# A change to a kernel

A Trainium2 kernel in Tile. Each change is traced through the code before it is run; then its result is given, and at the end why.

## The inputs

The reference program's inputs, by name, type and shape:

~~~text
x: float32 [32, 64, 256]
cond_1024: float32 [32, 256]
L0_cond_W: float32 [256, 512]
L0_cond_b: float32 [256]
L0_cond_alpha: float32 [256]
L0_ffn_W_A: float32 [8, 64, 256]
L0_ffn_W_B: float32 [8, 512, 64]
L0_ffn_W_up: float32 [8, 512, 256]
L0_ffn_W_down: float32 [8, 256, 512]
L1_cond_Wx: float32 [256, 256]
L1_cond_Wh: float32 [256, 256]
L1_cond_b: float32 [256]
L1_ffn_w1: float32 [1024, 256]
L1_ffn_w2: float32 [256, 1024]
~~~

## The kernel

This version passes the check below.

~~~python
from contextlib import ExitStack
import concourse.bass as bass
import concourse.tile as tile
from concourse import mybir
from concourse._compat import with_exitstack
from concourse.masks import make_identity
F32 = mybir.dt.float32
BF = mybir.dt.bfloat16
I32 = mybir.dt.int32
U32 = mybir.dt.uint32
AF = mybir.ActivationFunctionType
ALU = mybir.AluOpType
AX = mybir.AxisListType
PSUM = bass.MemoryType.PSUM
DRAM = bass.MemoryType.DRAM
SP = mybir.EngineType.SP
P = 128
B, T, D = 32, 64, 256
KC = D // P
TB = 256
NB = B * T // TB
NS = TB // B
TT = TB // P
E, R, F = 8, 64, 512
FC = F // P
REG = B * T
NT = (2 * B * T - E) // P + E
ROWS = E * REG + E * P
FC_R = 512
WBC = F // 2
WAC = KC * P
HID = 1024
HC = HID // P
EPS = 1e-5
MAGIC = 1.5 * 2.0**23
@with_exitstack
def two_layer_kernel(
    ctx: ExitStack,
    tc: tile.TileContext,
    x_tok: bass.AP,
    x_t: bass.AP,
    cond_t: bass.AP,
    w_c: bass.AP,
    b_c: bass.AP,
    alpha: bass.AP,
    w_a: bass.AP,
    w_b: bass.AP,
    w_up: bass.AP,
    w_dn: bass.AP,
    w_x: bass.AP,
    w_h: bass.AP,
    b_h: bass.AP,
    w1: bass.AP,
    w2: bass.AP,
    out: bass.AP,
):
    nc = tc.nc
    const = ctx.enter_context(tc.tile_pool(name="const", bufs=1))
    keep = ctx.enter_context(tc.tile_pool(name="keep", bufs=1))
    blk = ctx.enter_context(tc.tile_pool(name="blk", bufs=3))
    work = ctx.enter_context(tc.tile_pool(name="work", bufs=3))
    small = ctx.enter_context(tc.tile_pool(name="small", bufs=4))
    wts_p = ctx.enter_context(tc.tile_pool(name="wts_p", bufs=3))
    dram = ctx.enter_context(tc.tile_pool(name="dram", bufs=1, space=DRAM))
    ps_s = ctx.enter_context(tc.tile_pool(name="ps_s", bufs=1, space=PSUM))
    ps_g = ctx.enter_context(tc.tile_pool(name="ps_g", bufs=1, space=PSUM))
    ps_u = ctx.enter_context(tc.tile_pool(name="ps_u", bufs=1, space=PSUM))
    ps_m = ctx.enter_context(tc.tile_pool(name="ps_m", bufs=4, space=PSUM))
    def load(ap, tag, eng=None):
        t = const.tile(list(ap.shape), F32, tag=tag, name=tag)
        (eng or nc.sync).dma_start(out=t, in_=ap)
        return t
    xT, xtok = {}, {}
    def load_xT(k):
        xT[k] = blk.tile([P, KC, TB], F32, tag="xT", name=f"xT{k}")
        nc.sync.dma_start(out=xT[k], in_=x_t[:, k])
    wc = load(w_c, "wc")
    load_xT(0)
    condT = load(cond_t, "condT", nc.gpsimd)
    bc = load(b_c, "bc", nc.gpsimd)
    al = load(alpha, "al", nc.gpsimd)
    load_xT(1)
    wa = load(w_a, "wa")
    wx = load(w_x, "wx")
    wh = load(w_h, "wh")
    bh = load(b_h, "bh")
    w1f = load(w1, "w1f")
    w2f = load(w2, "w2f")
    ident = const.tile([P, P], F32, tag="ident", name="ident")
    make_identity(nc, ident)
    ident_b = const.tile([P, P], BF, tag="identb", name="ident_b")
    nc.vector.tensor_copy(ident_b, ident)
    ones = const.tile([P, TB], F32, tag="ones", name="ones")
    nc.gpsimd.memset(ones, 1.0)
    ones_b = const.tile([P, P], BF, tag="onesb", name="ones_b")
    nc.gpsimd.memset(ones_b, 1.0)
    before_f = const.tile([P, P], F32, tag="before_f", name="before_f")
    nc.gpsimd.affine_select(
        out=before_f, in_=ones[:, 0:P], pattern=[[1, P]], compare_op=ALU.is_gt,
        fill=0.0, base=0, channel_multiplier=-1,
    )
    before = const.tile([P, P], BF, tag="before", name="before")
    nc.vector.tensor_copy(before, before_f)
    half = const.tile([P, 2], F32, tag="half", name="half")
    nc.gpsimd.memset(half, 0.5)
    eid = const.tile([P, E], F32, tag="eid", name="eid")
    ebase = const.tile([P, E], F32, tag="ebase", name="ebase")
    for e in range(E):
        nc.gpsimd.memset(eid[:, e : e + 1], float(e))
        nc.gpsimd.memset(ebase[:, e : e + 1], float(e * REG))
    tno = const.tile([1, NT], F32, tag="tno", name="tno")
    for i in range(NT):
        nc.gpsimd.memset(tno[:, i : i + 1], float(i))
    leak1 = const.tile([P, KC], F32, tag="leak1", name="leak1")
    nc.vector.tensor_scalar(leak1, al, -1.0, 1.0, ALU.mult, ALU.add)
    leak = const.tile([P, KC, B], F32, tag="leak", name="leak")
    nc.vector.tensor_copy(leak, leak1.unsqueeze(2).to_broadcast([P, KC, B]))
    xg_rows = dram.tile([ROWS, D], F32, tag="xg_rows", name="xg_rows")
    yg_rows = dram.tile([NT * P, D], F32, tag="yg_rows", name="yg_rows")
    zero = const.tile([P, FC_R // P * D], F32, tag="zero", name="zero")
    nc.vector.memset(zero, 0.0)
    parts = xg_rows[0 : E * REG, :].rearrange("(e c p r) d -> c p e (r d)", e=E, p=P, r=FC_R // P)
    clears = [
        nc.scalar.dma_start(
            out=parts[c], in_=zero.unsqueeze(1).to_broadcast([P, E, FC_R // P * D])
        )
        for c in range(REG // FC_R)
    ]
    for r0 in range(E * REG, ROWS, FC_R):
        nc.scalar.dma_start(
            out=xg_rows[r0 : r0 + FC_R, :].rearrange("(p r) d -> p (r d)", p=P), in_=zero
        )
    w_ab = dram.tile([E, P, WBC + WAC], F32, tag="w_ab", name="w_ab")
    for par in range(2):
        for h in range(2):
            nc.scalar.dma_start(
                out=w_ab[par::2, h * R : (h + 1) * R, 0:WBC].rearrange("q r f -> r q f"),
                in_=w_b[par * R : (par + 1) * R, :, h * WBC : (h + 1) * WBC],
            )
    for kc in range(KC):
        for h in range(2):
            c0 = WBC + kc * P + h * R
            nc.scalar.dma_start(
                out=w_ab[:, :, c0 : c0 + R].rearrange("e p r -> p e r"),
                in_=wa[:, kc, :].rearrange("p (e r) -> p e r", e=E),
            )
    hs, hs2 = {}, {}
    def prefill(pst, w, w0, bias, src):
        for c in range(KC):
            cols = slice(c * P, (c + 1) * P)
            nc.tensor.matmul(
                pst[:, c, :], bias[0:1, cols], ones[0:1, :],
                start=(c == 0), stop=False, skip_group_check=True,
            )
            for kc in range(KC):
                nc.tensor.matmul(
                    pst[:, c, :], w[:, w0 + kc, cols], src[:, kc, :],
                    start=False, stop=(kc == KC - 1), skip_group_check=True,
                )
    def recur(pst, w, hp, t):
        s = slice(t * B, (t + 1) * B)
        for c in range(KC):
            for kc in range(KC):
                nc.tensor.matmul(
                    pst[:, c, s], w[:, kc, c * P : (c + 1) * P], hp[:, kc, :],
                    start=False, stop=(kc == KC - 1), skip_group_check=True,
                )
    def scan1(k):
        pst = ps_s.tile([P, KC, TB], F32, tag="s1", name=f"s1_{k}")
        prefill(pst, wc, KC, bc, xT[k])
        hs[k] = blk.tile([P, KC, TB], F32, tag="hs", name=f"hs{k}")
        for t in range(NS):
            s = slice(t * B, (t + 1) * B)
            if t:
                hp = hs[k][:, :, (t - 1) * B : t * B]
            else:
                hp = hs[k - 1][:, :, TB - B : TB] if k else condT
            v = small.tile([P, KC, B], F32, tag="v", name="v")
            nc.gpsimd.tensor_tensor(v, hp, leak, ALU.mult)
            recur(pst, wc, hp, t)
            g = small.tile([P, KC, B], F32, tag="g", name="g")
            nc.scalar.activation(g, pst[:, :, s], AF.Sigmoid)
            gz = small.tile([P, KC, B], F32, tag="gz", name="gz")
            nc.vector.tensor_tensor(gz, g, xT[k][:, :, s], ALU.mult)
            pre = small.tile([P, KC, B], F32, tag="pre", name="pre")
            nc.vector.tensor_tensor(pre, gz, v, ALU.add)
            nc.scalar.activation(hs[k][:, :, s], pre, AF.Tanh)
            yield
    taken = keep.tile([P, E], BF, tag="taken", name="taken")
    nc.gpsimd.memset(taken, 0.0)
    sels = keep.tile([P, NB * TT, 2, E], F32, tag="sels", name="sels")
    slot_f = keep.tile([P, NB * TT, 2], F32, tag="slot_f", name="slot_f")
    wts = {}
    scatters = []
    def route(k):
        for tt in range(TT):
            n = k * TT + tt
            cols = slice(tt * P, (tt + 1) * P)
            pg = ps_m.tile([P, E * R], F32, tag="m", name="pg")
            for kc in range(KC):
                nc.tensor.matmul(
                    pg, hs[k][:, kc, cols], wa[:, kc, :],
                    start=(kc == 0), stop=(kc == KC - 1),
                )
            sq = work.tile([P, E, R], F32, tag="sq", name="sq", bufs=2)
            nc.scalar.activation(sq, pg.rearrange("p (e r) -> p e r", e=E), AF.Square)
            sc = small.tile([P, E], F32, tag="sc", name="sc")
            nc.vector.tensor_reduce(sc, sq, AX.X, ALU.add)
            yield
            pt = ps_m.tile([P, D], F32, tag="m", name="pth")
            for c in range(KC):
                nc.tensor.transpose(pt[:, c * P : (c + 1) * P], hs[k][:, c, cols], ident)
            htok = work.tile([P, D], F32, tag="htok", name="htok")
            nc.scalar.activation(htok, pt, AF.Copy)
            top = small.tile([P, E], F32, tag="top", name="top")
            nc.vector.max(top, sc)
            best = small.tile([P, E], U32, tag="best", name="best")
            nc.vector.max_index(best, top, sc)
            bestf = small.tile([P, 2], F32, tag="bestf", name="bestf")
            nc.vector.tensor_copy(bestf, best[:, 0:2])
            sel = sels[:, n]
            for i in range(2):
                nc.vector.tensor_scalar(sel[:, i, :], eid, bestf[:, i : i + 1], None, ALU.is_equal)
            both = small.tile([P, E], BF, tag="both", name="both")
            nc.vector.tensor_tensor(both, sel[:, 0, :], sel[:, 1, :], ALU.add)
            pr = ps_m.tile([P, E], F32, tag="m", name="prk")
            nc.tensor.matmul(pr, before, both, start=True, stop=False)
            nc.tensor.matmul(pr, ones_b, taken, start=False, stop=True)
            nc.vector.tensor_tensor(taken, taken, both, ALU.add)
            yield
            row = small.tile([P, E], F32, tag="row", name="row")
            nc.vector.tensor_tensor(row, pr, ebase, ALU.add)
            mine = small.tile([P, 2, E], F32, tag="mine", name="mine")
            for i in range(2):
                nc.vector.tensor_tensor(mine[:, i, :], sel[:, i, :], row, ALU.mult)
            nc.vector.tensor_reduce(slot_f[:, n], mine, AX.X, ALU.add)
            slot = small.tile([P, 2], I32, tag="slot", name="slot")
            nc.vector.tensor_copy(slot, slot_f[:, n])
            for i in range(2):
                s = nc.gpsimd.indirect_dma_start(
                    out=xg_rows[:, :],
                    out_offset=bass.IndirectOffsetOnAxis(ap=slot[:, i : i + 1], axis=0),
                    in_=htok[:, :], in_offset=None,
                    bounds_check=E * REG - 1, oob_is_err=True,
                )
                for other in scatters:
                    tc.declare_no_dep(s.ins, other.ins, reason="rows of their own")
                for c, other in enumerate(clears):
                    if c * FC_R >= (k + 1) * TB:
                        tc.declare_no_dep(s.ins, other.ins, reason="rows out of reach so far")
                scatters.append(s)
            root = small.tile([P, 2], F32, tag="root", name="root")
            nc.gpsimd.tensor_tensor(root, top[:, 0:2], half, ALU.pow)
            dif = small.tile([P, 2], F32, tag="dif", name="dif")
            nc.vector.tensor_tensor(dif[:, 0:1], root[:, 0:1], root[:, 1:2], ALU.subtract)
            nc.vector.tensor_tensor(dif[:, 1:2], root[:, 1:2], root[:, 0:1], ALU.subtract)
            wts[n] = keep.tile([P, 2], F32, tag=f"wts{n}", name=f"wts{n}")
            nc.scalar.activation(wts[n], dif, AF.Sigmoid)
            yield
    table = keep.tile([1, 2, NT], I32, tag="table", name="table")
    yrow = keep.tile([P, NB * TT, 2], I32, tag="yrow", name="yrow")
    def make_table():
        pc = ps_m.tile([P, E], F32, tag="m", name="pc")
        nc.tensor.matmul(pc, ones_b, taken, start=True, stop=True)
        te = small.tile([P, E], F32, tag="te", name="te")
        nc.vector.tensor_scalar(te, pc, 1.0 / P, 0.5 - 0.5 / P, ALU.mult, ALU.add)
        nc.vector.tensor_scalar(te, te, MAGIC, -MAGIC, ALU.add, ALU.add)
        cum = small.tile([P, E], F32, tag="cum", name="cum")
        nc.vector.tensor_tensor_scan(cum, ones[:, 0:E], te, 0.0, ALU.mult, ALU.add)
        step = small.tile([1, E], F32, tag="step", name="step")
        nc.vector.tensor_scalar(step, te[0:1, :], -float(P), float(REG), ALU.mult, ALU.add)
        past = small.tile([1, NT, E], F32, tag="past", name="past")
        nc.vector.tensor_tensor(
            past, cum[0:1, :].unsqueeze(1).to_broadcast([1, NT, E]),
            tno.unsqueeze(2).to_broadcast([1, NT, E]), ALU.is_le,
        )
        tab = small.tile([1, 2, NT], F32, tag="tab", name="tab")
        nc.vector.tensor_reduce(tab[:, 0, :], past, AX.X, ALU.add)
        nc.vector.tensor_tensor(past, past, step.unsqueeze(1).to_broadcast([1, NT, E]), ALU.mult)
        nc.vector.tensor_reduce(tab[:, 1, :], past, AX.X, ALU.add)
        nc.vector.scalar_tensor_tensor(
            tab[:, 1, :], tno, float(P), tab[:, 1, :], ALU.mult, ALU.add
        )
        nc.vector.tensor_scalar(tab[:, 0, :], tab[:, 0, :], float(E - 1), None, ALU.min)
        nc.vector.tensor_copy(table, tab)
        gap = small.tile([P, E], F32, tag="gap", name="gap")
        nc.vector.tensor_tensor(gap, cum, te, ALU.subtract)
        nc.vector.scalar_tensor_tensor(gap, gap, float(P), ebase, ALU.mult, ALU.subtract)
        shift = small.tile([P, NB * TT * 2, E], F32, tag="shift", name="shift", bufs=1)
        nc.vector.tensor_tensor(
            shift, sels.rearrange("p n i e -> p (n i) e"),
            gap.unsqueeze(1).to_broadcast([P, NB * TT * 2, E]), ALU.mult,
        )
        moved = small.tile([P, NB * TT * 2], F32, tag="moved", name="moved", bufs=1)
        nc.vector.tensor_reduce(moved, shift, AX.X, ALU.add)
        nc.vector.tensor_tensor(
            yrow.rearrange("p n i -> p (n i)"), moved,
            slot_f.rearrange("p n i -> p (n i)"), ALU.add,
        )
    wab, wue, wde, xg, xgT, ghT, aT, ys = {}, {}, {}, {}, {}, {}, {}, {}
    def t_load(i):
        e_i = nc.values_load(
            table[0:1, 0, i : i + 1], [SP], min_val=0, max_val=E - 1,
            skip_runtime_bounds_check_because="held to E - 1 when the table is made",
        )
        r_i = nc.values_load(
            table[0:1, 1, i : i + 1], [SP], min_val=0, max_val=ROWS - P,
            skip_runtime_bounds_check_because="tiles start in a region or in the spare one",
        )
        xg[i] = work.tile([P, D], F32, tag="xg", name=f"xg{i}")
        nc.sync.dma_start(out=xg[i], in_=xg_rows[bass.ds(r_i, P), :])
        wab[i] = wts_p.tile([P, WBC + WAC], F32, tag="wab", name=f"wab{i}")
        nc.sync.dma_start(out=wab[i], in_=w_ab[bass.ds(e_i, 1)].rearrange("o p c -> (o p) c"))
        wue[i] = wts_p.tile([P, KC, F], F32, tag="wue", name=f"wue{i}")
        nc.sync.dma_start(out=wue[i], in_=w_up[:, bass.ds(e_i, 1)].rearrange("p o k f -> p (o k) f"))
        wde[i] = wts_p.tile([P, FC, D], F32, tag="wde", name=f"wde{i}")
        nc.sync.dma_start(out=wde[i], in_=w_dn[:, bass.ds(e_i, 1)].rearrange("p o c d -> p (o c) d"))
    def t_turn(i):
        pt = ps_m.tile([P, KC, P], F32, tag="m", name="ptx")
        for c in range(KC):
            nc.tensor.transpose(pt[:, c, :], xg[i][:, c * P : (c + 1) * P], ident)
        xgT[i] = work.tile([P, KC, P], F32, tag="xgT", name=f"xgT{i}")
        nc.vector.tensor_copy(xgT[i], pt)
    def t_gh(i):
        pt = ps_m.tile([P, P], F32, tag="m", name="pgh")
        for kc in range(KC):
            nc.tensor.matmul(
                pt, wab[i][:, WBC + kc * P : WBC + (kc + 1) * P], xgT[i][:, kc, :],
                start=(kc == 0), stop=(kc == KC - 1),
            )
        ghT[i] = work.tile([P, P], F32, tag="ghT", name=f"ghT{i}")
        nc.vector.tensor_copy(ghT[i], pt)
    sls = {}
    def t_g(i):
        g = ps_g.tile([P, 2, F], F32, tag="g", name="g")
        for j in range(FC // 2):
            for h in range(2):
                rows = slice(h * R, (h + 1) * R)
                nc.tensor.matmul(
                    g[:, h, j * P : (j + 1) * P],
                    wab[i][rows, j * P : (j + 1) * P], ghT[i][rows, :],
                    start=True, stop=True,
                )
        gv = g[:, :, 0 : 2 * P]
        sg = work.tile([P, 2, 2 * P], F32, tag="sg", name="sg")
        nc.scalar.activation(sg, gv, AF.Sigmoid)
        sls[i] = work.tile([P, 2, 2 * P], F32, tag="sl", name="sl")
        nc.vector.tensor_tensor(sls[i], sg, gv, ALU.mult)
    def t_up(i):
        u = ps_u.tile([P, FC, P], F32, tag="u", name="u")
        for f in range(FC):
            for kc in range(KC):
                nc.tensor.matmul(
                    u[:, f, :], wue[i][:, kc, f * P : (f + 1) * P], xgT[i][:, kc, :],
                    start=(kc == 0), stop=(kc == KC - 1),
                )
            if f == 1:
                yield
        aT[i] = work.tile([P, FC, P], F32, tag="a", name=f"a{i}")
        nc.vector.tensor_tensor(
            aT[i], sls[i].rearrange("p h (j c) -> p (h j) c", c=P), u, ALU.mult
        )
    def t_down(i):
        y = ps_m.tile([P, D], F32, tag="m", name="y")
        for f in range(FC):
            nc.tensor.matmul(
                y, aT[i][:, f, :], wde[i][:, f, :],
                start=(f == 0), stop=(f == FC - 1),
            )
            if f == 1:
                yield
        ys[i] = work.tile([P, D], F32, tag="ys", name=f"ys{i}")
        nc.scalar.activation(ys[i], y, AF.Copy)
        nc.sync.dma_start(out=yg_rows[i * P : (i + 1) * P, :], in_=ys[i])
    def tiles(ns):
        ns = list(ns)
        for j in range(-2, len(ns) + 1):
            at = lambda d: ns[j + d] if 0 <= j + d < len(ns) else None
            if j == -2:
                t_load(ns[0])
                if len(ns) > 1:
                    t_load(ns[1])
            if at(0) is not None:
                t_g(at(0))
                yield
                yield from t_up(at(0))
                yield
            if at(1) is not None:
                t_gh(at(1))
            if at(2) is not None:
                if j + 2 > 1:
                    t_load(at(2))
                t_turn(at(2))
            yield
            if at(-1) is not None:
                yield from t_down(at(-1))
                yield
    acc = {}
    def combine(k):
        acc[k] = blk.tile([P, TT, D], F32, tag="acc", name=f"acc{k}")
        xk = blk.tile([P, TT, D], F32, tag="xtok", name=f"xtok{k}")
        nc.sync.dma_start(out=xk, in_=x_tok[:, k])
        for tt in range(TT):
            n = k * TT + tt
            for i in range(2):
                yi = work.tile([P, D], F32, tag=f"y{i}", name="yi")
                nc.gpsimd.indirect_dma_start(
                    out=yi[:, :], out_offset=None, in_=yg_rows[:, :],
                    in_offset=bass.IndirectOffsetOnAxis(ap=yrow[:, n, i : i + 1], axis=0),
                    bounds_check=NT * P - 1, oob_is_err=True,
                )
                nc.vector.scalar_tensor_tensor(
                    acc[k][:, tt, :], yi, wts[n][:, i : i + 1],
                    acc[k][:, tt, :] if i else xk[:, tt, :], ALU.mult, ALU.add,
                )
            yield
    def scan2(k):
        xn = work.tile([P, KC, TB], F32, tag="xn", name="xn", bufs=2)
        pt = ps_m.tile([P, KC, TB], F32, tag="m", name="pt")
        for c in range(KC):
            for tt in range(TT):
                nc.tensor.transpose(
                    pt[:, c, tt * P : (tt + 1) * P], acc[k][:, tt, c * P : (c + 1) * P], ident
                )
        nc.scalar.activation(xn, pt, AF.Copy)
        pst = ps_s.tile([P, KC, TB], F32, tag="s1", name=f"s2_{k}")
        prefill(pst, wx, 0, bh, xn)
        hs2[k] = blk.tile([P, KC, TB], F32, tag="hs", name=f"hs2_{k}")
        yield
        for t in range(NS):
            s = slice(t * B, (t + 1) * B)
            if t:
                hp = hs2[k][:, :, (t - 1) * B : t * B]
            else:
                hp = hs2[k - 1][:, :, TB - B : TB] if k else condT
            recur(pst, wh, hp, t)
            nc.scalar.activation(hs2[k][:, :, s], pst[:, :, s], AF.Tanh)
            yield
    wq, ws_ = {}, {}
    def quant_w(name, src):
        n1, n2 = src.shape[1], src.shape[2]
        part = small.tile([P, 1], F32, tag="part", name="part")
        nc.vector.tensor_reduce(part, src, AX.XY, ALU.add, apply_absolute_value=True)
        pm = ps_m.tile([P, 1], F32, tag="m", name="pm")
        nc.tensor.matmul(pm, ones[:, 0:P], part, start=True, stop=True)
        s = const.tile([P, 1], F32, tag=f"s_{name}", name=f"s_{name}")
        nc.vector.tensor_scalar(s, pm, 1.0 / (P * n1 * n2), EPS, ALU.mult, ALU.max)
        inv = small.tile([P, 1], F32, tag="inv", name="inv")
        nc.vector.reciprocal(inv, s)
        q = const.tile([P, n1, n2], BF, tag=f"q_{name}", name=f"q_{name}")
        nc.vector.tensor_scalar(src, src, inv, 1.0, ALU.mult, ALU.min)
        nc.vector.tensor_scalar(src, src, -1.0, MAGIC, ALU.max, ALU.add)
        nc.vector.tensor_scalar(q, src, -MAGIC, None, ALU.add)
        wq[name], ws_[name] = q, s
    def quant_x(src, n, s_w, tag):
        am = small.tile([P, 1], F32, tag=f"am{tag}", name="am")
        nc.vector.tensor_reduce(am, src, AX.X, ALU.max, apply_absolute_value=True)
        nc.vector.tensor_scalar(am, am, EPS, None, ALU.max)
        sc = small.tile([P, 1], F32, tag=f"qs{tag}", name="qs")
        nc.vector.reciprocal(sc, am)
        nc.vector.tensor_scalar(sc, sc, 127.0, None, ALU.mult)
        dq = small.tile([P, 1], F32, tag=f"dq{tag}", name="dq")
        nc.vector.tensor_scalar(dq, am, 1.0 / 127.0, s_w, ALU.mult, ALU.mult)
        r = work.tile([P, n], F32, tag=f"r{tag}", name="r", bufs=2)
        nc.vector.tensor_scalar(r, src, sc, MAGIC, ALU.mult, ALU.add)
        q = work.tile([P, n], BF, tag=f"q{tag}", name="q", bufs=2)
        nc.vector.tensor_scalar(q, r, -MAGIC, 127.0, ALU.add, ALU.min)
        return q, dq
    def turn(q, n, tag):
        pt = ps_m.tile([P, n, P], BF, tag="m", name="ptb")
        for c in range(n):
            nc.tensor.transpose(pt[:, c, :], q[:, c * P : (c + 1) * P], ident_b)
        qT = work.tile([P, n, P], BF, tag=f"qT{tag}", name="qT", bufs=2)
        nc.vector.tensor_scalar(qT, pt, -128.0, None, ALU.max)
        return qT
    def ffn2(k):
        q1T, dq1, h1 = [], [], []
        for tt in range(TT):
            pt = ps_m.tile([P, D], F32, tag="m", name="ph")
            for c in range(KC):
                nc.tensor.transpose(
                    pt[:, c * P : (c + 1) * P], hs2[k][:, c, tt * P : (tt + 1) * P], ident
                )
            q, dq = quant_x(pt, D, ws_["w1"], "a")
            dq1.append(dq)
            yield
            q1T.append(turn(q, KC, "a"))
            yield
        for tt in range(TT):
            h = work.tile([P, HID], F32, tag="h1", name="h1", bufs=2)
            for o in range(HID // 512):
                cols = slice(o * 512, (o + 1) * 512)
                pm = ps_m.tile([P, 512], F32, tag="m", name="pm1")
                for kc in range(KC):
                    nc.tensor.matmul(
                        pm, q1T[tt][:, kc, :], wq["w1"][:, kc, cols],
                        start=(kc == 0), stop=(kc == KC - 1),
                    )
                nc.scalar.activation(h[:, cols], pm, AF.Gelu, scale=dq1[tt])
            h1.append(h)
        yield
        for tt in range(TT):
            q, dq2 = quant_x(h1[tt], HID, ws_["w2"], "b")
            yield
            q2T = turn(q, HC, "b")
            yield
            po = ps_m.tile([P, D], F32, tag="m", name="po")
            for c in range(HC):
                nc.tensor.matmul(
                    po, q2T[:, c, :], wq["w2"][:, c, :],
                    start=(c == 0), stop=(c == HC - 1),
                )
            o = work.tile([P, D], F32, tag="o", name="o")
            nc.vector.scalar_tensor_tensor(o, po, dq2, acc[k][:, tt, :], ALU.mult, ALU.add)
            r0 = k * TB + tt * P
            nc.sync.dma_start(out=out[r0 : r0 + P, :], in_=o)
            yield
    def run(*gens):
        for g in gens:
            for _ in g:
                pass
    def weave(a, b):
        for _ in a:
            next(b, None)
        run(b)
    behind = iter(())
    for k in range(NB):
        if k + 2 < NB:
            load_xT(k + 2)
        weave(scan1(k), behind)
        behind = route(k)
    run(behind)
    make_table()
    quant_w("w1", w1f)
    quant_w("w2", w2f)
    run(tiles(range(NT)))
    run(combine(0))
    for k in range(NB + 1):
        ahead = iter(())
        if k < NB:
            ahead = scan2(k)
        if k + 1 < NB:
            run(combine(k + 1))
        behind = ffn2(k - 1) if k else iter(())
        weave(ahead, behind)
def _layouts(i):
    def split(a, n):
        return a.reshape(n, P, *a.shape[1:]).swapaxes(0, 1)
    xs = i["x"].transpose(1, 0, 2).reshape(B * T, D)
    return {
        "x_tok": xs.reshape(NB, TT, P, D).transpose(2, 0, 1, 3),
        "x_t": xs.reshape(NB, TB, KC, P).transpose(3, 0, 2, 1),
        "cond_t": split(i["cond_1024"].T, KC),
        "w_c": split(i["L0_cond_W"].T, 2 * KC),
        "b_c": i["L0_cond_b"].reshape(1, D),
        "alpha": i["L0_cond_alpha"].reshape(KC, P).T,
        "w_a": split(i["L0_ffn_W_A"].reshape(E * R, D).T, KC),
        "w_b": i["L0_ffn_W_B"].reshape(E // 2, 2, F, R).transpose(1, 3, 0, 2).reshape(P, E // 2, F),
        "w_up": i["L0_ffn_W_up"].reshape(E, F, KC, P).transpose(3, 0, 2, 1),
        "w_dn": i["L0_ffn_W_down"].reshape(E, D, FC, P).transpose(3, 0, 2, 1),
        "w_x": split(i["L1_cond_Wx"], KC),
        "w_h": split(i["L1_cond_Wh"], KC),
        "b_h": i["L1_cond_b"].reshape(1, D),
        "w1": split(i["L1_ffn_w1"].T, KC),
        "w2": split(i["L1_ffn_w2"].T, HC),
    }
def kernel(**inputs):
    import numpy as _np
    import concourse.bacc as _bacc
    import concourse.tile as _tile
    from concourse.bass_utils import run_bass_kernel_spmd as _run
    nc = _bacc.Bacc("TRN2", target_bir_lowering=False, num_devices=1)
    arrays, args = {}, []
    for name, a in _layouts({k: _np.asarray(v) for k, v in inputs.items()}).items():
        a = _np.ascontiguousarray(a)
        arrays[f"in_{name}_dram"] = a
        args.append(nc.dram_tensor(f"in_{name}_dram", a.shape, F32, kind="ExternalInput").ap())
    args.append(nc.dram_tensor("out_dram", (B * T, D), F32, kind="ExternalOutput").ap())
    with _tile.TileContext(nc) as tc:
        two_layer_kernel(tc, *args)
    r = _run(nc, [arrays], core_ids=[0])
    got = r.results[0]["out_dram"]
    return _np.ascontiguousarray(got.reshape(T, B, D).transpose(1, 0, 2))
~~~

## The check

Each version is built for the chip and then run in the instruction-level simulator with its race detector on. The run must end, and the outputs must be finite and agree with the reference within bounds. A version can fail by a data race, a semaphore race, a deadlock, NaN or inf, wrong values, a read of memory that it has not written, or a refusal by the build. The simulator fills memory that was never written with NaN and refuses most reads of bytes that still belong to an earlier tile. Tile gives a tile its slot at its first write; tiles of one tag take their slots in the order in which the code first writes them, while other ready work may be reordered; a deadlock over slots is found when the kernel is built.

## Change 1, to the kernel above

~~~diff
--- before.py
+++ after.py
@@ -23,12 +23,20 @@
 TT = TB // P
 E, R, F = 8, 64, 512
 FC = F // P
-REG = B * T
+NTT = NB * TT
+REG = B * T + P
 NT = (2 * B * T - E) // P + E
-ROWS = E * REG + E * P
-FC_R = 512
+NS_T = NT - 2 * B * T // P
+ROWS = E * REG + NS_T * P
+RW = D + 2
+YROWS = 2 * B * T + (E + NS_T) * P
+G = 4
+GW = P // G
 WBC = F // 2
 WAC = KC * P
+AHEAD = 3
+WB = AHEAD + 2
+XB = AHEAD + 4
 HID = 1024
 HC = HID // P
 EPS = 1e-5
@@ -60,7 +68,7 @@
     blk = ctx.enter_context(tc.tile_pool(name="blk", bufs=3))
     work = ctx.enter_context(tc.tile_pool(name="work", bufs=3))
     small = ctx.enter_context(tc.tile_pool(name="small", bufs=4))
-    wts_p = ctx.enter_context(tc.tile_pool(name="wts_p", bufs=3))
+    wts_p = ctx.enter_context(tc.tile_pool(name="wts_p", bufs=WB))
     dram = ctx.enter_context(tc.tile_pool(name="dram", bufs=1, space=DRAM))
     ps_s = ctx.enter_context(tc.tile_pool(name="ps_s", bufs=1, space=PSUM))
     ps_g = ctx.enter_context(tc.tile_pool(name="ps_g", bufs=1, space=PSUM))
@@ -84,8 +92,7 @@
     wx = load(w_x, "wx")
     wh = load(w_h, "wh")
     bh = load(b_h, "bh")
-    w1f = load(w1, "w1f")
-    w2f = load(w2, "w2f")
+    w1f = load(w1, "wf", nc.gpsimd)
     ident = const.tile([P, P], F32, tag="ident", name="ident")
     make_identity(nc, ident)
     ident_b = const.tile([P, P], BF, tag="identb", name="ident_b")
@@ -105,42 +112,41 @@
     nc.gpsimd.memset(half, 0.5)
     eid = const.tile([P, E], F32, tag="eid", name="eid")
     ebase = const.tile([P, E], F32, tag="ebase", name="ebase")
-    for e in range(E):
-        nc.gpsimd.memset(eid[:, e : e + 1], float(e))
-        nc.gpsimd.memset(ebase[:, e : e + 1], float(e * REG))
     tno = const.tile([1, NT], F32, tag="tno", name="tno")
-    for i in range(NT):
-        nc.gpsimd.memset(tno[:, i : i + 1], float(i))
+    zrow = keep.tile([P, E + NS_T, RW], F32, tag="zrow", name="zrow")
+    ezero = const.tile([P, E], F32, tag="ezero", name="ezero")
+    def more_constants():
+        nc.gpsimd.iota(eid, [[1, E]], channel_multiplier=0, allow_small_or_imprecise_dtypes=True)
+        nc.gpsimd.iota(ebase, [[REG, E]], channel_multiplier=0, allow_small_or_imprecise_dtypes=True)
+        nc.gpsimd.iota(tno, [[1, NT]], channel_multiplier=0, allow_small_or_imprecise_dtypes=True)
+        nc.gpsimd.memset(zrow, 0.0)
+        nc.gpsimd.iota(
+            zrow[:, :, D].bitcast(I32), [[P, E + NS_T]], base=2 * B * T, channel_multiplier=1
+        )
+        nc.gpsimd.iota(
+            ezero, [[REG, E]], channel_multiplier=1, allow_small_or_imprecise_dtypes=True
+        )
     leak1 = const.tile([P, KC], F32, tag="leak1", name="leak1")
     nc.vector.tensor_scalar(leak1, al, -1.0, 1.0, ALU.mult, ALU.add)
     leak = const.tile([P, KC, B], F32, tag="leak", name="leak")
     nc.vector.tensor_copy(leak, leak1.unsqueeze(2).to_broadcast([P, KC, B]))
-    xg_rows = dram.tile([ROWS, D], F32, tag="xg_rows", name="xg_rows")
-    yg_rows = dram.tile([NT * P, D], F32, tag="yg_rows", name="yg_rows")
-    zero = const.tile([P, FC_R // P * D], F32, tag="zero", name="zero")
-    nc.vector.memset(zero, 0.0)
-    parts = xg_rows[0 : E * REG, :].rearrange("(e c p r) d -> c p e (r d)", e=E, p=P, r=FC_R // P)
-    clears = [
-        nc.scalar.dma_start(
-            out=parts[c], in_=zero.unsqueeze(1).to_broadcast([P, E, FC_R // P * D])
-        )
-        for c in range(REG // FC_R)
-    ]
-    for r0 in range(E * REG, ROWS, FC_R):
-        nc.scalar.dma_start(
-            out=xg_rows[r0 : r0 + FC_R, :].rearrange("(p r) d -> p (r d)", p=P), in_=zero
-        )
+    more_constants()
+    xg_rows = dram.tile([ROWS, RW], F32, tag="xg_rows", name="xg_rows")
+    yd_rows = dram.tile([YROWS, D], F32, tag="yd_rows", name="yd_rows")
+    spare = nc.sync.dma_start(
+        out=xg_rows[E * REG : ROWS, :].rearrange("(n p) d -> p n d", p=P), in_=zrow[:, E:, :]
+    )
     w_ab = dram.tile([E, P, WBC + WAC], F32, tag="w_ab", name="w_ab")
     for par in range(2):
         for h in range(2):
-            nc.scalar.dma_start(
+            nc.sync.dma_start(
                 out=w_ab[par::2, h * R : (h + 1) * R, 0:WBC].rearrange("q r f -> r q f"),
                 in_=w_b[par * R : (par + 1) * R, :, h * WBC : (h + 1) * WBC],
             )
     for kc in range(KC):
         for h in range(2):
             c0 = WBC + kc * P + h * R
-            nc.scalar.dma_start(
+            nc.sync.dma_start(
                 out=w_ab[:, :, c0 : c0 + R].rearrange("e p r -> p e r"),
                 in_=wa[:, kc, :].rearrange("p (e r) -> p e r", e=E),
             )
@@ -161,10 +167,12 @@
         s = slice(t * B, (t + 1) * B)
         for c in range(KC):
             for kc in range(KC):
-                nc.tensor.matmul(
-                    pst[:, c, s], w[:, kc, c * P : (c + 1) * P], hp[:, kc, :],
-                    start=False, stop=(kc == KC - 1), skip_group_check=True,
-                )
+                for j in range(G):
+                    f = c * P + j * GW
+                    nc.tensor.matmul(
+                        pst[j * GW : (j + 1) * GW, c, s], w[:, kc, f : f + GW], hp[:, kc, :],
+                        start=False, stop=(kc == KC - 1), skip_group_check=True,
+                    )
     def scan1(k):
         pst = ps_s.tile([P, KC, TB], F32, tag="s1", name=f"s1_{k}")
         prefill(pst, wc, KC, bc, xT[k])
@@ -188,9 +196,6 @@
             yield
     taken = keep.tile([P, E], BF, tag="taken", name="taken")
     nc.gpsimd.memset(taken, 0.0)
-    sels = keep.tile([P, NB * TT, 2, E], F32, tag="sels", name="sels")
-    slot_f = keep.tile([P, NB * TT, 2], F32, tag="slot_f", name="slot_f")
-    wts = {}
     scatters = []
     def route(k):
         for tt in range(TT):
@@ -210,15 +215,20 @@
             pt = ps_m.tile([P, D], F32, tag="m", name="pth")
             for c in range(KC):
                 nc.tensor.transpose(pt[:, c * P : (c + 1) * P], hs[k][:, c, cols], ident)
-            htok = work.tile([P, D], F32, tag="htok", name="htok")
-            nc.scalar.activation(htok, pt, AF.Copy)
+            htok = work.tile([P, 2, RW], F32, tag="htok", name="htok")
+            nc.gpsimd.iota(
+                htok[:, :, D].bitcast(I32), [[B * T, 2]], base=n * P, channel_multiplier=1
+            )
+            nc.scalar.activation(
+                htok[:, :, 0:D], pt.unsqueeze(1).to_broadcast([P, 2, D]), AF.Copy
+            )
             top = small.tile([P, E], F32, tag="top", name="top")
             nc.vector.max(top, sc)
             best = small.tile([P, E], U32, tag="best", name="best")
             nc.vector.max_index(best, top, sc)
             bestf = small.tile([P, 2], F32, tag="bestf", name="bestf")
             nc.vector.tensor_copy(bestf, best[:, 0:2])
-            sel = sels[:, n]
+            sel = small.tile([P, 2, E], F32, tag="sel", name="sel")
             for i in range(2):
                 nc.vector.tensor_scalar(sel[:, i, :], eid, bestf[:, i : i + 1], None, ALU.is_equal)
             both = small.tile([P, E], BF, tag="both", name="both")
@@ -233,35 +243,35 @@
             mine = small.tile([P, 2, E], F32, tag="mine", name="mine")
             for i in range(2):
                 nc.vector.tensor_tensor(mine[:, i, :], sel[:, i, :], row, ALU.mult)
-            nc.vector.tensor_reduce(slot_f[:, n], mine, AX.X, ALU.add)
             slot = small.tile([P, 2], I32, tag="slot", name="slot")
-            nc.vector.tensor_copy(slot, slot_f[:, n])
-            for i in range(2):
-                s = nc.gpsimd.indirect_dma_start(
-                    out=xg_rows[:, :],
-                    out_offset=bass.IndirectOffsetOnAxis(ap=slot[:, i : i + 1], axis=0),
-                    in_=htok[:, :], in_offset=None,
-                    bounds_check=E * REG - 1, oob_is_err=True,
-                )
-                for other in scatters:
-                    tc.declare_no_dep(s.ins, other.ins, reason="rows of their own")
-                for c, other in enumerate(clears):
-                    if c * FC_R >= (k + 1) * TB:
-                        tc.declare_no_dep(s.ins, other.ins, reason="rows out of reach so far")
-                scatters.append(s)
+            slot_f = small.tile([P, 2], F32, tag="slot_f", name="slot_f")
+            nc.vector.tensor_reduce(slot_f, mine, AX.X, ALU.add)
+            nc.vector.tensor_copy(slot, slot_f)
             root = small.tile([P, 2], F32, tag="root", name="root")
             nc.gpsimd.tensor_tensor(root, top[:, 0:2], half, ALU.pow)
             dif = small.tile([P, 2], F32, tag="dif", name="dif")
             nc.vector.tensor_tensor(dif[:, 0:1], root[:, 0:1], root[:, 1:2], ALU.subtract)
             nc.vector.tensor_tensor(dif[:, 1:2], root[:, 1:2], root[:, 0:1], ALU.subtract)
-            wts[n] = keep.tile([P, 2], F32, tag=f"wts{n}", name=f"wts{n}")
-            nc.scalar.activation(wts[n], dif, AF.Sigmoid)
-            yield
+            nc.scalar.activation(htok[:, :, D + 1], dif, AF.Sigmoid)
+            yield
+            for i in range(2):
+                scatter(htok[:, i, :], slot[:, i : i + 1])
+            yield
+    def scatter(rows, slot):
+        s = nc.gpsimd.indirect_dma_start(
+            out=xg_rows[:, :],
+            out_offset=bass.IndirectOffsetOnAxis(ap=slot, axis=0),
+            in_=rows, in_offset=None, bounds_check=E * REG - 1, oob_is_err=True,
+        )
+        for other in scatters + [spare]:
+            tc.declare_no_dep(s.ins, other.ins, reason="rows of their own")
+        scatters.append(s)
     table = keep.tile([1, 2, NT], I32, tag="table", name="table")
-    yrow = keep.tile([P, NB * TT, 2], I32, tag="yrow", name="yrow")
     def make_table():
         pc = ps_m.tile([P, E], F32, tag="m", name="pc")
         nc.tensor.matmul(pc, ones_b, taken, start=True, stop=True)
+        zslot = small.tile([P, E], I32, tag="zslot", name="zslot")
+        nc.vector.tensor_tensor(zslot, pc, ezero, ALU.add)
         te = small.tile([P, E], F32, tag="te", name="te")
         nc.vector.tensor_scalar(te, pc, 1.0 / P, 0.5 - 0.5 / P, ALU.mult, ALU.add)
         nc.vector.tensor_scalar(te, te, MAGIC, -MAGIC, ALU.add, ALU.add)
@@ -283,20 +293,8 @@
         )
         nc.vector.tensor_scalar(tab[:, 0, :], tab[:, 0, :], float(E - 1), None, ALU.min)
         nc.vector.tensor_copy(table, tab)
-        gap = small.tile([P, E], F32, tag="gap", name="gap")
-        nc.vector.tensor_tensor(gap, cum, te, ALU.subtract)
-        nc.vector.scalar_tensor_tensor(gap, gap, float(P), ebase, ALU.mult, ALU.subtract)
-        shift = small.tile([P, NB * TT * 2, E], F32, tag="shift", name="shift", bufs=1)
-        nc.vector.tensor_tensor(
-            shift, sels.rearrange("p n i e -> p (n i) e"),
-            gap.unsqueeze(1).to_broadcast([P, NB * TT * 2, E]), ALU.mult,
-        )
-        moved = small.tile([P, NB * TT * 2], F32, tag="moved", name="moved", bufs=1)
-        nc.vector.tensor_reduce(moved, shift, AX.X, ALU.add)
-        nc.vector.tensor_tensor(
-            yrow.rearrange("p n i -> p (n i)"), moved,
-            slot_f.rearrange("p n i -> p (n i)"), ALU.add,
-        )
+        for e in range(E):
+            scatter(zrow[:, e, :], zslot[:, e : e + 1])
     wab, wue, wde, xg, xgT, ghT, aT, ys = {}, {}, {}, {}, {}, {}, {}, {}
     def t_load(i):
         e_i = nc.values_load(
@@ -307,7 +305,7 @@
             table[0:1, 1, i : i + 1], [SP], min_val=0, max_val=ROWS - P,
             skip_runtime_bounds_check_because="tiles start in a region or in the spare one",
         )
-        xg[i] = work.tile([P, D], F32, tag="xg", name=f"xg{i}")
+        xg[i] = wts_p.tile([P, RW], F32, tag="xg", name=f"xg{i}", bufs=XB)
         nc.sync.dma_start(out=xg[i], in_=xg_rows[bass.ds(r_i, P), :])
         wab[i] = wts_p.tile([P, WBC + WAC], F32, tag="wab", name=f"wab{i}")
         nc.sync.dma_start(out=wab[i], in_=w_ab[bass.ds(e_i, 1)].rearrange("o p c -> (o p) c"))
@@ -330,7 +328,7 @@
             )
         ghT[i] = work.tile([P, P], F32, tag="ghT", name=f"ghT{i}")
         nc.vector.tensor_copy(ghT[i], pt)
-    sls = {}
+    sls, stores = {}, []
     def t_g(i):
         g = ps_g.tile([P, 2, F], F32, tag="g", name="g")
         for j in range(FC // 2):
@@ -342,9 +340,9 @@
                     start=True, stop=True,
                 )
         gv = g[:, :, 0 : 2 * P]
-        sg = work.tile([P, 2, 2 * P], F32, tag="sg", name="sg")
+        sg = work.tile([P, 2, 2 * P], F32, tag="sg", name="sg", bufs=2)
         nc.scalar.activation(sg, gv, AF.Sigmoid)
-        sls[i] = work.tile([P, 2, 2 * P], F32, tag="sl", name="sl")
+        sls[i] = work.tile([P, 2, 2 * P], F32, tag="sl", name="sl", bufs=2)
         nc.vector.tensor_tensor(sls[i], sg, gv, ALU.mult)
     def t_up(i):
         u = ps_u.tile([P, FC, P], F32, tag="u", name="u")
@@ -356,7 +354,7 @@
                 )
             if f == 1:
                 yield
-        aT[i] = work.tile([P, FC, P], F32, tag="a", name=f"a{i}")
+        aT[i] = work.tile([P, FC, P], F32, tag="a", name=f"a{i}", bufs=2)
         nc.vector.tensor_tensor(
             aT[i], sls[i].rearrange("p h (j c) -> p (h j) c", c=P), u, ALU.mult
         )
@@ -370,50 +368,49 @@
             if f == 1:
                 yield
         ys[i] = work.tile([P, D], F32, tag="ys", name=f"ys{i}")
-        nc.scalar.activation(ys[i], y, AF.Copy)
-        nc.sync.dma_start(out=yg_rows[i * P : (i + 1) * P, :], in_=ys[i])
+        nc.scalar.activation(ys[i], y, AF.Identity, scale=xg[i][:, D + 1 : D + 2])
+        s = nc.gpsimd.indirect_dma_start(
+            out=yd_rows[:, :],
+            out_offset=bass.IndirectOffsetOnAxis(ap=xg[i][:, D : D + 1].bitcast(I32), axis=0),
+            in_=ys[i][:, :], in_offset=None, bounds_check=YROWS - 1, oob_is_err=True,
+        )
+        for other in stores:
+            tc.declare_no_dep(s.ins, other.ins, reason="rows of their own, or read by nobody")
+        stores.append(s)
     def tiles(ns):
         ns = list(ns)
+        at = lambda j: ns[j] if 0 <= j < len(ns) else None
         for j in range(-2, len(ns) + 1):
-            at = lambda d: ns[j + d] if 0 <= j + d < len(ns) else None
-            if j == -2:
-                t_load(ns[0])
-                if len(ns) > 1:
-                    t_load(ns[1])
-            if at(0) is not None:
-                t_g(at(0))
+            for d in range(AHEAD if j == -2 else 0):
+                t_load(at(d))
+            if at(j) is not None:
+                t_g(at(j))
                 yield
-                yield from t_up(at(0))
+                yield from t_up(at(j))
                 yield
-            if at(1) is not None:
-                t_gh(at(1))
-            if at(2) is not None:
-                if j + 2 > 1:
-                    t_load(at(2))
-                t_turn(at(2))
-            yield
-            if at(-1) is not None:
-                yield from t_down(at(-1))
+            if at(j + 1) is not None:
+                t_gh(at(j + 1))
+            if at(j + 2) is not None:
+                t_turn(at(j + 2))
+            if j >= 0 and at(j + AHEAD) is not None:
+                t_load(at(j + AHEAD))
+            yield
+            if at(j - 1) is not None:
+                yield from t_down(at(j - 1))
                 yield
     acc = {}
     def combine(k):
         acc[k] = blk.tile([P, TT, D], F32, tag="acc", name=f"acc{k}")
-        xk = blk.tile([P, TT, D], F32, tag="xtok", name=f"xtok{k}")
-        nc.sync.dma_start(out=xk, in_=x_tok[:, k])
-        for tt in range(TT):
-            n = k * TT + tt
-            for i in range(2):
-                yi = work.tile([P, D], F32, tag=f"y{i}", name="yi")
-                nc.gpsimd.indirect_dma_start(
-                    out=yi[:, :], out_offset=None, in_=yg_rows[:, :],
-                    in_offset=bass.IndirectOffsetOnAxis(ap=yrow[:, n, i : i + 1], axis=0),
-                    bounds_check=NT * P - 1, oob_is_err=True,
-                )
-                nc.vector.scalar_tensor_tensor(
-                    acc[k][:, tt, :], yi, wts[n][:, i : i + 1],
-                    acc[k][:, tt, :] if i else xk[:, tt, :], ALU.mult, ALU.add,
-                )
-            yield
+        nc.sync.dma_start(out=acc[k], in_=x_tok[:, k])
+        yk = blk.tile([P, 2, TT, D], F32, tag="yk", name=f"yk{k}", bufs=2)
+        for i in range(2):
+            r0 = i * B * T + k * TB
+            nc.sync.dma_start(
+                out=yk[:, i], in_=yd_rows[r0 : r0 + TB, :].rearrange("(t p) d -> p t d", p=P)
+            )
+        nc.vector.tensor_tensor(acc[k], acc[k], yk[:, 0], ALU.add)
+        nc.vector.tensor_tensor(acc[k], acc[k], yk[:, 1], ALU.add)
+        yield
     def scan2(k):
         xn = work.tile([P, KC, TB], F32, tag="xn", name="xn", bufs=2)
         pt = ps_m.tile([P, KC, TB], F32, tag="m", name="pt")
@@ -438,6 +435,8 @@
             yield
     wq, ws_ = {}, {}
     def quant_w(name, src):
+        if src is None:
+            src = load(w2.rearrange("p (k a) d -> p k (a d)", k=KC), "wf", nc.gpsimd)
         n1, n2 = src.shape[1], src.shape[2]
         part = small.tile([P, 1], F32, tag="part", name="part")
         nc.vector.tensor_reduce(part, src, AX.XY, ALU.add, apply_absolute_value=True)
@@ -448,10 +447,15 @@
         inv = small.tile([P, 1], F32, tag="inv", name="inv")
         nc.vector.reciprocal(inv, s)
         q = const.tile([P, n1, n2], BF, tag=f"q_{name}", name=f"q_{name}")
+        wq[name] = q if name == "w1" else q.rearrange("p k (a d) -> p (k a) d", d=D)
+        ws_[name] = s
+        yield
         nc.vector.tensor_scalar(src, src, inv, 1.0, ALU.mult, ALU.min)
+        yield
         nc.vector.tensor_scalar(src, src, -1.0, MAGIC, ALU.max, ALU.add)
+        yield
         nc.vector.tensor_scalar(q, src, -MAGIC, None, ALU.add)
-        wq[name], ws_[name] = q, s
+        yield
     def quant_x(src, n, s_w, tag):
         am = small.tile([P, 1], F32, tag=f"am{tag}", name="am")
         nc.vector.tensor_reduce(am, src, AX.X, ALU.max, apply_absolute_value=True)
@@ -461,7 +465,7 @@
         nc.vector.tensor_scalar(sc, sc, 127.0, None, ALU.mult)
         dq = small.tile([P, 1], F32, tag=f"dq{tag}", name="dq")
         nc.vector.tensor_scalar(dq, am, 1.0 / 127.0, s_w, ALU.mult, ALU.mult)
-        r = work.tile([P, n], F32, tag=f"r{tag}", name="r", bufs=2)
+        r = src if n == HID else work.tile([P, n], F32, tag=f"r{tag}", name="r", bufs=2)
         nc.vector.tensor_scalar(r, src, sc, MAGIC, ALU.mult, ALU.add)
         q = work.tile([P, n], BF, tag=f"q{tag}", name="q", bufs=2)
         nc.vector.tensor_scalar(q, r, -MAGIC, 127.0, ALU.add, ALU.min)
@@ -531,9 +535,12 @@
         behind = route(k)
     run(behind)
     make_table()
-    quant_w("w1", w1f)
-    quant_w("w2", w2f)
-    run(tiles(range(NT)))
+    def slowly(*gens):
+        for g in gens:
+            for _ in g:
+                for _ in range(8):
+                    yield
+    weave(tiles(range(NT)), slowly(quant_w("w1", w1f), quant_w("w2", None)))
     run(combine(0))
     for k in range(NB + 1):
         ahead = iter(())
~~~

### Trace

1. Hunks in order.
- Constants: REG = 2176, NT = 39, NS_T = 7, ROWS = 18304, RW = 258, YROWS = 6016, G = 4, GW = 32, WB = 5, XB = 7.
- `wts_p` bufs 3→5; `w1f` and later w2 share tag "wf" (bufs=1).
- `eid`, `ebase`, `tno` by iota; new `zrow` [P,15,258], `ezero`; clears removed; `spare` DMA; `w_ab` DMAs move to sync.
- `recur`: matmuls split into four 32-partition column groups.
- `route`: `htok` [P,2,258] carries row, index and weight; `sel` and `slot_f` become small tiles; scatter after a new yield.
- `make_table`: `zslot`, eight zero scatters.
- `t_load`: `xg` with 7 bufs; sg, sl, a drop to 2 bufs.
- `t_down`: scaled copy, indirect store to `yd_rows`.
- `tiles`: new load schedule. `combine`: direct loads into `yk`.
- `quant_w` becomes a generator woven with `tiles`; `quant_x` in place for HID.

2. Does the schedule load every tile once before use? At j=-2, `range(AHEAD)` loads 0, 1, 2, then `t_turn(0)`. j=-1: `t_gh(0)`, `t_turn(1)`, no load. j=0: g/up(0), gh(1), turn(2), load(3). j=1: turn(3), load(4), down(0). j=35: load(38). j=36: turn(38). j=39: down(38). Each turn(j+2) follows its load.

3. Slots. When load(j+3) is written, down(j-1) comes later in the same trip. So wde j-1..j+3 are live: 5 = WB. xg is read in down (columns D, D+1), so it also has 5 live against 7. aT: up(j) writes while aT[j-1] awaits down, 2 live, bufs=2; aT[j-2] was read in trip j-1. sl is consumed in the same trip. ghT and xgT stay within 3. "wf": the w2 load waits for the last read `q = src - MAGIC` of w1, which `slowly` emits earlier. yk is read inside `combine`. acc has k-1, k, k+1 live in 3. No slot cycle appears.

4. SBUF per partition, bytes.
- const: wc 4096, condT 256, bc 1024, al 32, wa 4096, wx 2048, wh 2048, bh 1024, wf 8192, ident 512+256, ones 1024+256, before 512+256, small constants about 350, leak 288, q 2×4096, s 64: about 34.5K.
- keep: zrow 15×1032 = 15480, table and taken about 350: 15.8K.
- blk: xT, hs, acc 6144 each, yk 2×4096: 26.6K.
- wts_p: (2048+4096+4096)×5 = 51200, xg 7×1056 = 7392: 58.6K.
- work: sq 4096, htok 3×2080 = 6240, xgT 3072, ghT 1536, sg/sl/a 12288, ys 3072, xn 4096, ra 2048, qa 1024, qb 4096, qTa 1024, qTb 4096, h1 8192, o 3072: 58.0K.
- small: v/g/gz/pre 4096, past 4992, tab 1280, about 25 tags × 128: 13.6K.
The total is about 207,100 bytes, or 202 KiB. The Trainium skill, "SBUF — State Buffer", gives about 208 KiB usable (212,992 bytes). The margin is near 5.8 KiB, so it fits narrowly. PSUM tags are unchanged.

5. `recur`. The output `pst[j*32:(j+1)*32, c, s]` starts at partitions 0, 32, 64, 96, with weight columns f..f+31, f = c·128 + 32j. The Trainium skill, "TensorE: Matmul & The Clock Gate", allows column tiles at those four starts, with the output start naming the tile. pst is 2×256 fp32, one bank. `prefill` clears it once with `start=(c == 0)` and writes all 128 partitions and 512 columns, so the written-bits are set and `start=False` adds. The groups share the same rows (K=128) and differ in quadrant, which the Trainium skill, "PSUM — Partial Sum Buffer", permits within one bank.

6. Are all rows of `xg_rows` that tiles read now written? Expert e with count n has te = ceil(n/128). Its tiles start at i·128 + Σ(REG − 128·te), that is e·REG plus the local tile×128. They read up to ceil(n/128)·128 ≤ n+127. Tokens fill rows 0..n-1. `zslot = pc + ezero` = n + e·REG + p covers n..n+127. The largest is 2048+127 = 2175 < REG, so there is no overlap with the next region and it stays within `bounds_check=E * REG - 1`. Surplus tiles start at 8·REG + (i − Σte)·128; Σte ≥ 32 gives at most 7 = NS_T, all written by `spare`. The last start is ROWS − P, matching `max_val`.

7. `declare_no_dep` among scatters and `spare`: token slots are unique (rank within tile plus earlier `taken`), zero rows lie above n, and spare rows lie above E·REG. `taken` in bf16 holds at most 16 per partition, exactly. The reading DMA in `t_load` has no such declaration of its own. `taken` is updated after `pr` reads it, as ordered by the tile.

8. `yd_rows`. A token row carries the index i·2048 + n·128 + p from `iota([[B * T, 2]], base=n * P, channel_multiplier=1)`. `combine` reads r0 = i·2048 + k·256 with "(t p)", giving row k·256 + t·128 + p, the same index. Each of the 4096 rows is written once. Zero rows carry 4096 + m·128 + p with m ≤ 14, the largest 6015 = YROWS−1. Do two stores hit one dummy row? Expert e's padding lies within its last tile only, and each spare tile has its own m, so every dummy index is used at most once.

9. Bytes of `htok`: columns 0..255 by the Copy, D by iota, D+1 by the Sigmoid, all before the scatter. `dif[:,0]` gives the weight of choice 0, matching the old `wts`. Do the raw integer bits in column D disturb compute? Transposes read only `xg[i][:, c*P:(c+1)*P]`; DMA copies the bits unchanged, and as fp32 they are small finite patterns. zrow has memset then iota on one column; both act on the same partitions, and Tile tracks the write-after-write. Zero rows have weight 0 and finite y.

10. Operand legality. `zslot` takes one PSUM input with an int32 output, and values stay below 2^24. The scale is an fp32 [P,1] SBUF pointer. The broadcast read of `pt` is a ScalarE PSUM read with a zero step in a later dim. The iotas write SBUF from GpSimd, and values up to 15359 are exact in fp32. Whether the builder accepts the strided iota output and the bitcast offset with row stride is not in the printed lines.

11. Quantisation. w2 viewed as [P,2,1024]: element count is 128·2048 as before, and the back-view "(k a) d" restores [P,8,256]. How far does the weave get? `tiles` yields about six times per tile, over 200 in all, against 8×8 = 64 steps; `run(b)` finishes any rest, so `wq` exists before `ffn2`. In-place `r = src` runs after the `am` reduce, and h1[tt] is not read later. The `pm` tile adds one short-lived "m" user among four slots; open groups there number at most y plus pm.

12. Weighing. Coverage of `xg_rows` and `yd_rows`, slot counts and written-bits all close on printed lines. The riskiest new access is the `xg_rows` read without the clears, closed by `scatter(zrow[:, e, :], zslot[:, e : e + 1])` with REG = B·T + P. The next risks are the narrow SBUF margin and operand forms that the builder may refuse. The version is expected to pass.

Verdict before the run: it passes the check (chance of passing: 66 in 100).

### Result

The version passed the check. It also gave the right result on a Trainium2 chip.

## Why change 1 passed

A near version failed with a data race:

~~~text
RaceCondition: Single-core race (core 0)
WRITE(yd_rows_142) without proper synchronization with prior op WRITE(yd_rows_142) that updates DMASW7_49 to 160, but this WRITE only waited on DMASW7_49 >= 144. Both are SDMA packets (numbered per (queue, engine) ring, over the whole run, in the order their producers registered them): prior is packet #79 on SWDGE queue 0 (qPoolDynamic) engine 15; current is packet #80 on SWDGE queue 0 (qPoolDynamic) engine 0: different SDMA engines of one queue, and nothing but a waited semaphore orders packets across engines. Remedy: wait the earlier DMA's semaphore before issuing the later one, or keep ever [cut]
[cut]
~~~

From that version to this one (the hunks that bear on the fault; 2 others are left out):

~~~diff
--- before.py
+++ after.py
@@ -27,7 +27,8 @@
 REG = B * T + P
 NT = (2 * B * T - E) // P + E
-ROWS = E * REG + P
+NS_T = NT - 2 * B * T // P
+ROWS = E * REG + NS_T * P
 RW = D + 2
-YROWS = 2 * B * T + P
+YROWS = 2 * B * T + (E + NS_T) * P
 G = 4
 GW = P // G
@@ -113,5 +114,5 @@
     ebase = const.tile([P, E], F32, tag="ebase", name="ebase")
     tno = const.tile([1, NT], F32, tag="tno", name="tno")
-    zrow = keep.tile([P, RW], F32, tag="zrow", name="zrow")
+    zrow = keep.tile([P, E + NS_T, RW], F32, tag="zrow", name="zrow")
     ezero = const.tile([P, E], F32, tag="ezero", name="ezero")
     def more_constants():
@@ -121,5 +122,5 @@
         nc.gpsimd.memset(zrow, 0.0)
         nc.gpsimd.iota(
-            zrow[:, D : D + 1].bitcast(I32), [[0, 1]], base=2 * B * T, channel_multiplier=1
+            zrow[:, :, D].bitcast(I32), [[P, E + NS_T]], base=2 * B * T, channel_multiplier=1
         )
         nc.gpsimd.iota(
@@ -133,5 +134,7 @@
     xg_rows = dram.tile([ROWS, RW], F32, tag="xg_rows", name="xg_rows")
     yd_rows = dram.tile([YROWS, D], F32, tag="yd_rows", name="yd_rows")
-    spare = nc.sync.dma_start(out=xg_rows[E * REG : ROWS, :], in_=zrow)
+    spare = nc.sync.dma_start(
+        out=xg_rows[E * REG : ROWS, :].rearrange("(n p) d -> p n d", p=P), in_=zrow[:, E:, :]
+    )
     w_ab = dram.tile([E, P, WBC + WAC], F32, tag="w_ab", name="w_ab")
     for par in range(2):
@@ -290,8 +293,7 @@
         )
         nc.vector.tensor_scalar(tab[:, 0, :], tab[:, 0, :], float(E - 1), None, ALU.min)
-        nc.vector.tensor_scalar(tab[:, 1, :], tab[:, 1, :], float(E * REG), None, ALU.min)
         nc.vector.tensor_copy(table, tab)
         for e in range(E):
-            scatter(zrow, zslot[:, e : e + 1])
+            scatter(zrow[:, e, :], zslot[:, e : e + 1])
     wab, wue, wde, xg, xgT, ghT, aT, ys = {}, {}, {}, {}, {}, {}, {}, {}
     def t_load(i):
~~~

The weakest place was the indirect store in `t_down`: each store to `yd_rows` is freed from every earlier one by `tc.declare_no_dep(s.ins, other.ins, reason="rows of their own, or read by nobody")`. The deciding rule: no two unordered DMAs may write one row, read or not. The message states it (only a waited semaphore orders packets across engines), and the Trainium skill, "DMA: Bandwidth & Descriptors", agrees that nothing orders DMAs across the 16 engines.

The iota `[[P, E + NS_T]], base=2 * B * T, channel_multiplier=1` gives padding block m the rows 4096 + 128m + p, m = 0..14, ending at 6015 = YROWS − 1. `scatter(zrow[:, e, :], ...)` gives each expert its own block, read only by that expert's last tile; `spare` gives each of up to 7 surplus tiles its own.

In the near version `[[0, 1]]` gave every padding row the index 4096 + p, and one `zrow` served all eight experts and the single spare block. Stores of different tiles then shared rows 4096..4223: the WRITE against WRITE on `yd_rows_142`. The message names no tiles; likely two padded or surplus ones. `combine` reads only rows 0..4095, so the output on a chip was likely unaffected (no chip run of that version is shown).

The trace in hindsight. The forecast was right. Step 8 decided it: "Do two stores hit one dummy row?", closed by one block m per expert and per surplus tile. Step 12 called the `xg_rows` read the riskiest access and did not list the `yd_rows` stores among the risks; the near run shows that those stores were a live risk. Step 10's bound, "values up to 15359", recounts as 7·2176 + 127 = 15359. Step 4's total rested on estimates ("about 25 tags × 128"); step 10 left builder acceptance of the strided iota and bitcast offset open. The result settles both: the build accepted them, and the chip run was right.

To carry over. Where indirect stores are freed from each other by `declare_no_dep`, list the destination index of every padding and spare row as well as the real ones, and check that no two stores share a row, even one that nothing reads.
